# A change to a kernel

A Trainium2 kernel in raw Bass for eight cores. Each change is traced through the code before it is run; then its result is given, and at the end why.

## The inputs

The reference program's inputs, by name, type and shape, before any split over the cores:

~~~text
L0_attn_x: float32 [4, 2048, 2048]
L0_attn_g_norm: float32 [2048]
L0_attn_Wq: float32 [2048, 2048]
L0_attn_Wkv: float32 [2048, 256]
L0_attn_Wout: float32 [2048, 2048]
L0_attn_g_out: float32 [2048]
L0_ffn_w_gate: float32 [8192, 2048]
L0_ffn_w_up: float32 [8192, 2048]
L0_ffn_w_down: float32 [2048, 8192]
~~~

## The kernel

This version passes the check below. Parts that the changes do not touch are left out, as marked.

~~~python
import itertools
import numpy as np
import ml_dtypes
from contextlib import ExitStack
import concourse.bass as bass
import concourse.mybir as mybir
from concourse.bass_utils import run_bass_kernel_spmd
F32 = mybir.dt.float32
BF16 = mybir.dt.bfloat16
I32 = mybir.dt.int32
F8 = mybir.dt.float8e4
AF = mybir.ActivationFunctionType
ALU = mybir.AluOpType
AX = mybir.AxisListType
BF = ml_dtypes.bfloat16
EPS = 1e-5
D, S, SA, I = 2048, 1024, 2048, 8192
DC, H, TT, TA, AC = 16, 16, 8, 16, 64
NSL = 128
SL_A, SL_B, SL_C, SL_D = 32, 28, 64, 24
N1 = SL_A + SL_B + SL_C + SL_D
KD = N1 - NSL
ND = 64 - KD
OT = 29
NKEEP, NRING = 6, 3
VALUES_AT = ((), (), (0,), (1,), (2,), (3,), (4, 5), (6,), (7,), (8,), (9,), (10, 11), (12,), (13,), (14,), (15,))
NW, NG, QG = 8, 8, 8
NY = 9
NLATE = 8
GLATE = 6
NTER = 64 - NLATE
NRES = 24
GRES = NRES // 8
MAGIC = 12582912.0
C_FW = float(np.float32(1.0) / np.float32(np.sqrt(np.float32(I))))
class Seq:
    def __init__(self, sem):
        self.sem, self.n = sem, 0
    def at(self, inst):
        inst.then_inc(self.sem, 1)
        self.n += 1
        return self.n
def build_program():
    nc = bass.Bass("TRN2", target_bir_lowering=False)
    def din(name, shape, dt=F32):
        return nc.dram_tensor(name, list(shape), dt, kind="ExternalInput").ap()
# ... lines 47 to 52 left out
    WoutG = din("WoutG", [4, 128, 4, D])
    WgT = din("WgT", [AC, 128, D])
    WuT = din("WuT", [AC, 128, D])
    WdT = din("WdT", [AC, 128, D])
    IDN = din("IDN", [128, 128], BF16)
    IDN32 = din("IDN32", [128, 128], F32)
    H128 = din("H128", [128, 128], BF16)
    H64x2 = din("H64x2", [128, 128], BF16)
    OUT = nc.dram_tensor("OUT", [S, D], F32, kind="ExternalOutput").ap().rearrange(
        "(t p) d -> t p d", p=128)
    s_scr = nc.dram_tensor("s_scr", [S, D], F32).ap().rearrange("(t p) d -> t p d", p=128)
    z1_scr = nc.dram_tensor("z1_scr", [NW, AC, 128, 256], BF16).ap()
    z1_rd = z1_scr.rearrange("w a (z q) f -> w (a z) q f", z=2)
    wd_scr = nc.dram_tensor("wd_scr", [128, AC, D], F8).ap()
    es = ExitStack()
    with es:
        def sbt(nm, shp, dt, st=es):
            return st.enter_context(nc.sbuf_tensor(nm, shp, dt))
        def sbt_top(nm, shp, dt, st=es):
            return st.enter_context(nc.sbuf_tensor(nm, shp, dt, side="right"))
        def pst(nm, shp, dt, st=es):
            return st.enter_context(nc.psum_tensor(nm, shp, dt))
        def sem(nm):
            return es.enter_context(nc.semaphore(nm))
        def sems(nm, n):
            return [sem(f"{nm}{i}") for i in range(n)]
# ... lines 79 to 110 left out
        sid = sbt("sid", [128, 128], BF16, ph)
# ... lines 112 to 139 left out
        qn = sbt("qn", [128, 3, 512], BF16, pa)
# ... lines 141 to 156 left out
        ktp = pst("ktp", [128, 1024], BF16, pp)
        qp = [pst(f"qp{i}", [128, 512], F32, pp) for i in range(3)]
        qtp = pst("qtp", [128, 1024], BF16, pp)
# ... lines 160 to 218 left out
        var_rdy, std_rdy, nb_rdy, xab_rdy, xn_rdy = (sem("var_rdy"), sem("std_rdy"), sem("nb_rdy"),
                                                     sem("xab_rdy"), sem("xn_rdy"))
        xtr, xtr_ev, kv_mm, k_ev, v_ev, k_sq, k_tr, k_trev = (sem("xtr"), sem("xtr_ev"), sem("kv_mm"), sem("k_ev"),
                                                              sem("v_ev"), sem("k_sq"), sem("k_tr"), sem("k_trev"))
        k_std, k_sc = sem("k_std"), sem("k_sc")
        i_q, i_tr, i_trev, i_dg, i_bc, i_ai = (sem("i_q"), sem("i_tr"), sem("i_trev"), sem("i_dg"), sem("i_bc"),
                                               sem("i_ai"))
        q_mm, q_sq, q_ss, q_std, q_n, q_tr, q_trev = (sem("q_mm"), sem("q_sq"), sem("q_ss"), sem("q_std"),
                                                      sem("q_n"), sem("q_tr"), sem("q_trev"))
        s_mm, s_exp, a_use, av_mm, av_ev, o_tr, o_trev = (sem("s_mm"), sem("s_exp"), sem("a_use"), sem("av_mm"),
                                                          sem("av_ev"), sem("o_tr"), sem("o_trev"))
# ... lines 230 to 234 left out
        st_z1 = sems("st_z1", 2)
        ld_wk = sems("ld_wk", NKEEP)
        ld_wd, wd_abs, wd_sum, wd_bc, wd_thr = (sems("ld_wd", 3), sem("wd_abs"), sem("wd_sum"), sem("wd_bc"),
                                                sem("wd_thr"))
        wd_sgn, wd_q, st_wd = sem("wd_sgn"), sem("wd_q"), sems("st_wd", 2)
        ld_wd8, ld_z1 = sems("ld_wd8", NG), sems("ld_z1", 3)
        z2_mm, z2_ev, z_q, z_s2 = sem("z2_mm"), sem("z2_ev"), sem("z_q"), sem("z_s2")
        ld_wl, wl_sgn, wl_q = sems("ld_wl", 3), sem("wl_sgn"), sem("wl_q")
        zm_rdy, zm_mm, zs_rdy, zs_mm = sem("zm_rdy"), sem("zm_mm"), sem("zs_rdy"), sem("zs_mm")
        t_ev, d_use, d_mm, d_silu, d_mul, o_rdy = (sem("t_ev"), sem("d_use"), sem("d_mm"), sem("d_silu"),
                                                  sem("d_mul"), sem("o_rdy"))
        ld_sx, st_o = sems("ld_sx", 2), sems("st_o", 2)
        def end_stage(eng):
            eng.drain().then_inc(stage_end, 1)
        def begin_stage(eng, k):
            eng.wait_ge(stage_end, 5 * k)
        def wd_items(oc):
            if oc < OT:
                return range(ND * oc // OT, ND * (oc + 1) // OT)
            if OT < oc < 63:
                return range(ND + NTER * (oc - OT - 1) // (62 - OT), ND + NTER * (oc - OT) // (62 - OT))
            return range(0)
        sum_slabs = [*range(5, NRES), *range(28, ND), 24, 25, 26, 27, 0, 1, 2, 3, 4]
        ternary_slabs = [24, 25, 26, 27, *range(NRES), *range(28, 8 * GLATE), *range(8 * GLATE + NLATE, AC)]
        def ring_place(n):
            if n < ND - NKEEP:
                return n
            if ND <= n < ND + NRING:
                return n - NKEEP - NRING
            return n - NKEEP - NKEEP - NRING if n >= ND + NRING + NKEEP else -1
        def kept_place(n):
            return n - ND + NKEEP if n < ND else n - ND - NRING
        def wd_tile(n):
            return wdraw[:, ring_place(n) % 3, :] if ring_place(n) >= 0 else wdk[:, kept_place(n), :]
        def wait_wd(eng, n):
            if ring_place(n) >= 0:
                eng.wait_ge(ld_wd[ring_place(n) % 3], 16 * (ring_place(n) // 3 + 1))
            else:
                eng.wait_ge(ld_wk[kept_place(n)], 16)
        def stored_place(j):
            return j if j < 4 else j - NRES if j >= 4 + NRES else -1
        def slabs_a(i):
            return range(SL_A * i // TA, SL_A * (i + 1) // TA)
        def slabs_b(u):
            return range(SL_A + SL_B * u // 32, SL_A + SL_B * (u + 1) // 32)
        def slabs_c(h):
            k0 = SL_A + SL_B
            return range(k0 + SL_C * h // H, k0 + SL_C * (h + 1) // H)
        def slabs_d(t):
            k0 = SL_A + SL_B + SL_C
            return range(k0 + 6 + 3 * t, k0 + 9 + 3 * t) if 0 <= t < 6 else range(k0, k0 + 6) if t < 0 else range(0)
        def slab_of(k):
            if k >= N1 - 4:
                return (0, 1, 64, 65)[k % 4]
            return k + 2 if k < 62 else k + 4
        def on_act(k):
            return k < SL_A or k >= SL_A + SL_B + SL_C or (k < SL_A + SL_B and k % 2 == 0)
        act_count = list(itertools.accumulate(int(on_act(k)) for k in range(N1)))
        dve_count = [k + 1 - n for k, n in enumerate(act_count)]
        def slab_out(k):
            n = slab_of(k)
            return wabs[:, n:n + 1] if n < NSL else wdabs[:, n - NSL:n - NSL + 1]
        def wait_slab_used(eng, k):
            if on_act(k):
                eng.wait_ge(m_act, act_count[k])
            else:
                eng.wait_ge(m_dve, dve_count[k])
        def wait_slab(eng, k):
            eng.wait_ge(ld_ring[k % 4], 16 * (k // 4 + 1))
        def sync_prog(sync):
            def ldslab(k):
                if k >= 4:
                    wait_slab_used(sync, k - 4)
                sync.dma_start(out=wraw[:, k % 4, :], in_=(WgT, WuT, WdT)[slab_of(k) // 64][slab_of(k) % 64 if slab_of(k) < NSL else slab_of(k) - NSL + ND]).then_inc(ld_ring[k % 4], 16)
            def ldx(i):
                if i >= 3:
                    if i - 3 < TT:
                        sync.wait_ge(i_q, i - 2)
                    else:
                        sync.wait_ge(xab_rdy, i - 2)
                sync.dma_start(out=xt[:, i % 3, :], in_=x_own[i] if i < TT else x_oth[i - TT]
                               ).then_inc(ld_x[i % 3], 16)
            ldx(0)
            sync.dma_start(out=sid[:], in_=IDN).then_inc(ld_const, 16)
            sync.dma_start(out=sid32[:], in_=IDN32).then_inc(ld_const, 16)
            sync.dma_start(out=sh128[:], in_=H128).then_inc(ld_const, 16)
# ... lines 321 to 342 left out
                        ldslab(k + 3)
                sync.wait_ge(n_rdy, t + 1)
                sync.dma_start(out=s_scr[t], in_=sT[:, t % 2, :]).then_inc(st_s[t % 2], 16)
            end_stage(sync)
            begin_stage(sync, 1)
            def ldgu(oc):
                for mi, w in enumerate((WgT, WuT)):
                    sl = 2 * mi + oc % 2
                    sync.wait_ge(w_q, 2 * (oc - 2) + mi + 1)
                    sync.dma_start(out=wraw[:, sl, :], in_=w[oc]).then_inc(ld_ring[sl], 16)
            def ldwd(k):
                r = ring_place(k)
                if r < 0:
                    sync.dma_start(out=wdk[:, kept_place(k), :], in_=WdT[sum_slabs[k]]).then_inc(ld_wk[kept_place(k)], 16)
                    return
                if 0 <= r - 3 < ND - NKEEP - NRING:
                    sync.wait_ge(wd_abs, r - 2)
                elif r >= 3:
                    held = r - 3 - (ND - NKEEP - NRING)
                    sync.wait_ge(wd_q, (held if held < NRING else held + NKEEP) + 1)
                sync.dma_start(out=wdraw[:, r % 3, :], in_=WdT[sum_slabs[k] if k < ND else ternary_slabs[k - ND]]
                               ).then_inc(ld_wd[r % 3], 16)
            def stz1(oc):
                sync.wait_ge(z_lo, oc + 1)
                sync.dma_start(out=z1_scr[:, oc, :, :].rearrange("w i f -> i w f"),
                               in_=z1st[:, oc % 2, :, :, :].rearrange("p w h t -> p w (h t)")
                               ).then_inc(st_z1[oc % 2], 16)
            ldwd(0)
            ldwd(1)
            for oc in range(AC):
                if oc + 2 < AC:
                    ldgu(oc + 2)
                for k in wd_items(oc):
                    j = k - ND
                    if j >= 0 and stored_place(j) >= 0:
                        b = stored_place(j) % 2
                        sync.wait_ge(wd_q, j + 1)
                        sync.dma_start(out=wd_scr[:, ternary_slabs[j], :], in_=wd8s[:, b, :]).then_inc(st_wd[b], 16)
                    if k + 2 < ND:
                        ldwd(k + 2)
                    elif 1 <= j <= NRING:
                        ldwd(k + NKEEP + NRING - 1)
                    elif j > NKEEP + NRING and j + 2 < NTER:
                        ldwd(k + 2)
                if oc:
                    stz1(oc - 1)
            stz1(AC - 1)
            for b in range(2):
                sync.wait_ge(st_wd[b], 16 * (NTER - NRES) // 2)
                sync.wait_ge(st_z1[b], 16 * 32)
            end_stage(sync)
            begin_stage(sync, 2)
            def ldz1(m):
                if m >= 3:
                    sync.wait_ge(z2_mm, 2 * (m - 3) + 2)
                sync.dma_start(out=z1r[:, m % 3, :, :, :].rearrange("p q h t -> p q (h t)"),
                               in_=z1_rd[m // NG, :, (m % NG) * QG:(m % NG + 1) * QG, :]).then_inc(ld_z1[m % 3], 16)
            for m in range(NW * NG):
                ldz1(m)
                if NG - 1 <= m < NG - 1 + GLATE - GRES:
                    g = m - NG + 1 + GRES
                    sync.dma_start(out=wd8[:, (g - GRES) * QG:(g - GRES + 1) * QG, :],
                                   in_=wd_scr[:, g * QG:(g + 1) * QG, :]).then_inc(ld_wd8[g], 16)
        def gpsimd_prog(gpsimd):
            gpsimd.wait_ge(ld_x[0], 16)
            gpsimd.dma_start(out=wkv[:], in_=WkvG).then_inc(ld_wkv, 16)
            for g in range(4):
                if g < 2:
                    gpsimd.wait_ge(xab_rdy, 5 + 5 * g)
                else:
                    gpsimd.wait_ge(q_mm, 8 * (g - 1))
                gpsimd.dma_start(out=wq[:, g % 2, :, :], in_=WqG[g]).then_inc(ld_wq[g % 2], 16)
            gpsimd.wait_ge(q_mm, 32)
            gpsimd.wait_ge(q_trev, 32)
            gpsimd.dma_start(out=goB[:], in_=g_outB).then_inc(ld_go, 16)
            for g in range(4):
# ... lines 419 to 424 left out
            def ldsx(n):
                c = slice((n % 4) * 512, (n % 4 + 1) * 512)
                gpsimd.dma_start(out=sx[:, n % 2, 0, :], in_=s_scr[n // 4][:, c]).then_inc(ld_sx[n % 2], 16)
                gpsimd.dma_start(out=sx[:, n % 2, 1, :], in_=x_own[n // 4][:, c]).then_inc(ld_sx[n % 2], 16)
            gpsimd.wait_ge(ld_z1[2], 16)
            for i in range(NLATE):
                if i >= 3:
                    gpsimd.wait_ge(wl_q, i - 2)
                gpsimd.dma_start(out=wdr[:, i % 3, :], in_=WdT[8 * GLATE + i]).then_inc(ld_wl[i % 3], 16)
            gpsimd.wait_ge(wl_q, NLATE)
            gpsimd.dma_start(out=wd8e[:], in_=wd_scr[:, AC - QG:AC, :]).then_inc(ld_wd8[NG - 1], 16)
            for b in range(2):
                gpsimd.wait_ge(st_s[b], 16 * (TT // 2))
# ... lines 438 to 448 left out
        def tensor_prog(tensor):
            def mm(out, w, x, start, stop, skip=False):
                return tensor.matmul(out, w, x, start=start, stop=stop, skip_group_check=skip)
# ... lines 452 to 454 left out
            def k_transp(i):
                tensor.wait_ge(k_ev, i + 1)
                if i:
                    tensor.wait_ge(k_trev, i)
                tensor.transpose(ktp[:, 0:128], xab[:, i % 2, 0:128], sid[:]).then_inc(k_tr, 1)
            for i in range(TA):
                tensor.wait_ge(xab_rdy, i + 1)
                for g in range(2):
                    if 2 <= i <= TT + 1:
                        tensor.wait_ge(i_trev, 2 * (i - 2) + g + 1)
                    elif i:
                        tensor.wait_ge(xtr_ev, 2 * (i - 1) + g + 1)
                    for j in range(8):
                        c = g * 8 + j
                        t = tensor.transpose(tp[g][:, j * 128:(j + 1) * 128], xab[:, i % 2, c * 128:(c + 1) * 128],
                                             sid[:])
                    t.then_inc(xtr, 1)
                if i:
# ... lines 473 to 476 left out
                for c in range(DC):
                    lhs = xaT[:, c, i * 128:(i + 1) * 128] if i < TT else xoT[:, i % 2, c, :]
                    t = mm(kvp[:, 0:256], lhs, wkv[:, c, :], c == 0, c == DC - 1)
                t.then_inc(kv_mm, 1)
                if 1 <= i <= TT:
                    r = i - 1
                    tensor.wait_ge(i_q, r + 1)
                    for g in range(2):
                        for j in range(8):
                            c = g * 8 + j
                            t = tensor.transpose(tp[g][:, j * 128:(j + 1) * 128], qb[:, r % 2, c * 128:(c + 1) * 128],
                                                 sid[:])
                        t.then_inc(i_tr, 1)
                    tensor.wait_ge(i_dg, r + 1)
                    if r:
                        tensor.wait_ge(i_ai, r)
                    mm(qp[0][:, 0:128], ones32[:], dg[:], True, True).then_inc(i_bc, 1)
            k_transp(TA - 1)
            def q_transp(u):
                tensor.wait_ge(q_n, u + 1)
                if u:
                    tensor.wait_ge(q_trev, u)
                for j in range(4):
                    t = tensor.transpose(qtp[:, j * 128:(j + 1) * 128], qn[:, u % 3, j * 128:(j + 1) * 128], sid[:])
                t.then_inc(q_tr, 1)
            tensor.wait_ge(i_ai, TT)
            for u in range(32):
                hg, tt = u // 8, u % 8
                if tt == 0:
                    tensor.wait_ge(ld_wq[hg % 2], 16 * (hg // 2 + 1))
                if u >= 3:
                    tensor.wait_ge(q_n, u - 2)
                for c in range(DC):
                    t = mm(qp[u % 3][:, :], xaT[:, c, tt * 128:(tt + 1) * 128], wq[:, hg % 2, c, :],
                           c == 0, c == DC - 1)
                t.then_inc(q_mm, 1)
                if u >= 2:
                    q_transp(u - 2)
            q_transp(30)
            q_transp(31)
            def scores(n):
                h, kc = n // TA, n % TA
                if n >= 2:
                    tensor.wait_ge(s_exp, n - 1)
                for ns in range(2):
                    t = mm(psS[n % 2][:, ns * 512:(ns + 1) * 512], khT[:, kc * 128:(kc + 1) * 128],
                           qhT[:, h, ns * 512:(ns + 1) * 512], True, True)
                t.then_inc(s_mm, 1)
            def values(n):
                h, kc = n // TA, n % TA
                tensor.wait_ge(s_exp, n + 1)
                for b in range(3):
                    if kc == 0 and h:
                        tensor.wait_ge(av_ev, 3 * (h - 1) + b + 1)
                    for j in range(3 if b < 2 else 2):
                        q = 3 * b + j
                        t = mm(pav[b][:, j * 129:(j + 1) * 129], attnU[:, n % 8, q * 128:(q + 1) * 128],
                               vT1[:, kc, 0:129], kc == 0 and j == 0, kc == TA - 1, skip=True)
                    if kc == TA - 1:
                        t.then_inc(av_mm, 1)
                if kc < TA - 1:
                    t.then_inc(a_use, 1)
            def o_transp(h):
                tensor.wait_ge(av_ev, 3 * h + 3)
                if h:
                    tensor.wait_ge(o_trev, h)
                for q in range(TT):
                    t = tensor.transpose(pot[:, q * 128:(q + 1) * 128], oh[:, h % 2, q, :], sid[:])
                t.then_inc(o_tr, 1)
            tensor.wait_ge(k_trev, TA)
            tensor.wait_ge(q_trev, 32)
            scores(0)
            scores(1)
# ... lines 550 to 573 left out
            def chain(oc, mi):
                ps, done = ((pg, g_mm), (pu, u_mm))[mi]
                tensor.wait_ge(w_q, 2 * oc + mi + 1)
                if oc:
                    tensor.wait_ge((g_ev, y_rdy)[mi], oc)
                for c in range(DC):
                    for ns in range(2):
                        t = mm(ps[:, ns * 512:(ns + 1) * 512], wt[:, oc % 2, mi, c, :],
                               iaT[:, c, ns * 512:(ns + 1) * 512], c == 0, c == DC - 1)
                t.then_inc(done, 1)
            def hadamard(oc):
                tensor.wait_ge(y_lo, oc + 1)
                if oc:
                    tensor.wait_ge(z_lo, oc)
                for ns in range(2):
                    cols = slice(ns * 512, (ns + 1) * 512)
                    mm(pz[:, cols], sh128[:], yhi[:, oc % 2, cols], True, False)
                    t = mm(pz[:, cols], sh128[:], ylo[:, oc % 2, cols], False, True)
                t.then_inc(h_mm, 1)
            for oc in range(AC):
                chain(oc, 0)
                if oc > 0:
                    hadamard(oc - 1)
                if oc == OT:
                    tensor.wait_ge(wd_sum, 1)
                    mm(pm[:, 0:1], ones32[:], wsum[:, 2:3], True, True).then_inc(wd_bc, 1)
                chain(oc, 1)
            hadamard(AC - 1)
            end_stage(tensor)
            begin_stage(tensor, 2)
            def second(w, g):
                m = w * NG + g
                tensor.wait_ge(ld_z1[m % 3], 16 * (m // 3 + 1))
                for hb in range(2):
                    if m:
                        tensor.wait_ge(z2_ev, 2 * (m - 1) + hb + 1)
                    ps = pzw[hb][:, :].rearrange("p (q t) -> p q t", q=4)
                    mm(ps, sh64[:], z1r[:, m % 3, 4 * hb:4 * hb + 4, 0, :], True, False)
                    mm(ps, sh64[:], z1r[:, m % 3, 4 * hb:4 * hb + 4, 1, :], False, True).then_inc(z2_mm, 1)
            def max_to_tokens(w):
                tensor.wait_ge(zm_rdy, w + 1)
                mm(pq[w % 2][:, 0:128], zmx[:], sid32[:], True, True).then_inc(zm_mm, 1)
            def scale_to_rows(w):
                tensor.wait_ge(zs_rdy, w + 1)
                mm(pq[w % 2][:, 128:256], ones32[:], zmg[:], True, True).then_inc(zs_mm, 1)
            def down(w, g, half):
                if half == 0:
                    tensor.wait_ge(t_ev, w * NG + g + 1)
                    if w == 0 and GLATE <= g < NG - 1:
                        tensor.wait_ge(wl_q, 8 * (g - GLATE) + 8)
                    elif w == 0 and g >= GRES:
                        tensor.wait_ge(ld_wd8[g], 16)
                ks = range(4 * half, 4 * half + 4)
                by_bank = (g, half) in ((0, 0), (NG - 1, 1))
                for k, n in [(k, n) for n in range(4) for k in ks] if by_bank else [(k, n) for k in ks for n in range(4)]:
                    q = g * QG + k
                    wrow = wd8k[:, q, :] if q < NRES else wd8[:, q - NRES, :] if q < AC - QG else wd8e[:, q - AC + QG, :]
                    if q == 0 and w:
                        tensor.wait_ge(d_silu, 4 * (w - 1) + n + 1)
                    t = mm(pd[:, n * 512:(n + 1) * 512], y2T[:, (w * NG + g) % NY, k, :], wrow[:, n * 512:(n + 1) * 512],
                           q == 0, q == AC - 1)
                    if q == AC - 1:
                        t.then_inc(d_mm, 1)
                if half == 1 and g < NG - 1:
                    t.then_inc(d_use, 1)
            for g in range(NG):
                second(0, g)
            max_to_tokens(0)
            scale_to_rows(0)
            for w in range(NW):
                late = 6 if w == 0 else 0
                if w + 1 < NW and late == 0:
                    second(w + 1, 0)
                for s in range(2 * NG):
                    down(w, s // 2, s % 2)
                    if w + 1 < NW:
                        if 0 <= s + 1 - late < NG:
                            second(w + 1, s + 1 - late)
                        if s == (13 if w == 0 and late > 3 else 11 if w == 0 else 8):
                            max_to_tokens(w + 1)
                        if s == (14 if w == 0 and late > 3 else 12 if w == 0 else 9):
                            scale_to_rows(w + 1)
        def vector_prog(vector):
            vq = Seq(vsem)
            def after(n):
                vector.wait_ge(vsem, n)
            vector.memset(ones32[:], 1.0).then_inc(ones_rdy, 1)
            vector.memset(nmag[:], -MAGIC)
            vector.memset(epsB[:, 0:1], EPS)
            vector.memset(epsB[:, 1:2], EPS * EPS)
            vector.memset(epsB[:, 2:3], 1e-12 / 16.0)
            vector.memset(epsB[:, 3:4], 1e-12 / 4096.0).then_inc(ones_rdy, 1)
            vector.memset(vT1[:, :, 128:129], 1.0)
            vector.wait_ge(ld_const, 80)
            def moments(i):
                p = i % 2
                vector.wait_ge(ld_x[i % 3], 16 * (i // 3 + 1))
                for c in range(4):
                    n = vq.at(vector.bn_stats(stats6[:, p, c, :], xt[:, i % 3, c * 512:(c + 1) * 512]))
                after(n)
                if i >= 2:
                    vector.wait_ge(nb_rdy, i - 1)
                    vector.wait_ge(std_rdy, i - 1)
                vector.bn_aggr(stats2[:, p, :], stats6[:, p, :, :]).then_inc(var_rdy, 1)
            def rscales(i):
                p = i % 2
                vector.wait_ge(std_rdy, i + 1)
                if i >= 2:
                    vector.wait_ge(xab_rdy, i - 1)
                    vector.wait_ge(xn_rdy, min(i - 1, TT))
                after(vq.at(vector.reciprocal(rstd[:, p, :], sqv[:, p, :])))
                vector.tensor_scalar(nbias[:, p, :], rstd[:, p, :], stats2[:, p, 0:1], -1.0, ALU.mult, ALU.mult
                                     ).then_inc(nb_rdy, 1)
            def quantize(i):
                b = i % 2
                xs = xt[:, i % 3, :]
                vector.wait_ge(xn_rdy, i + 1)
                after(vq.at(vector.tensor_reduce(amaxv[:], xs, AX.X, ALU.max, apply_absolute_value=True)))
                after(vq.at(vector.tensor_scalar_max(amaxv[:], amaxv[:], EPS)))
                n = vq.at(vector.tensor_scalar_mul(ainv_all[:, i:i + 1], amaxv[:], 1.0 / 128.0))
# ... lines 694 to 703 left out
            def x_evict(i):
                for g in range(2):
                    dst = xaT[:, g * 8:g * 8 + 8, i * 128:(i + 1) * 128] if i < TT else xoT[:, i % 2, g * 8:g * 8 + 8, :]
                    vector.wait_ge(xtr, 2 * i + g + 1)
                    if i - 2 >= TT:
                        vector.wait_ge(kv_mm, i - 1)
                    vector.tensor_mul(dst, tp[g][:, :].rearrange("p (c t) -> p c t", c=8),
                                      gT[:, g * 8:g * 8 + 8].rearrange("p (c o) -> p c o", o=1).broadcast_to([128, 8, 128])
                                      ).then_inc(xtr_ev, 1)
            def kv_evict(i):
                vector.wait_ge(kv_mm, i + 1)
                vector.wait_ge(xtr, 2 * i + 2)
                vector.tensor_copy(xab[:, i % 2, 0:128], kvp[:, 0:128]).then_inc(k_ev, 1)
                vector.tensor_copy(vT1[:, i, 0:128], kvp[:, 128:256]).then_inc(v_ev, 1)
            def k_evict(i):
                vector.wait_ge(k_tr, i + 1)
                vector.tensor_copy(khT[:, i * 128:(i + 1) * 128], ktp[:, 0:128]).then_inc(k_trev, 1)
            def a_evict(i):
                vector.wait_ge(i_bc, i + 1)
                vector.tensor_copy(aivB[:, i * 128:(i + 1) * 128], qp[0][:, 0:128]).then_inc(i_ai, 1)
# ... lines 724 to 741 left out
            def slab_sum(k):
                wait_slab(vector, k)
                vector.tensor_reduce(slab_out(k), wraw[:, k % 4, :], AX.X, ALU.add, apply_absolute_value=True
                                     ).then_inc(m_dve, 1)
# ... lines 746 to 765 left out
            def o_evict(h):
                vector.wait_ge(o_tr, h + 1)
                vector.tensor_copy(qhT[:, h, :], pot[:, :]).then_inc(o_trev, 1)
# ... lines 769 to 813 left out
            vector.wait_ge(m_bc, 1)
            after(vq.at(vector.tensor_scalar(mB[:, 0:2], pwo[0][:, 0:2], 1.0 / (I * D), EPS, ALU.mult, ALU.max)))
            vector.tensor_scalar_mul(thrB[:, 0:2], mB[:, 0:2], 0.5)
            vector.wait_ge(i_ai, TT)
# ... lines 818 to 822 left out
            def tern(oc):
                for mi in range(2):
                    sl = 2 * mi + oc % 2
                    vector.wait_ge(w_sgn, 2 * oc + mi + 1)
                    if oc >= 2:
                        vector.wait_ge((g_mm, u_mm)[mi], oc - 1)
                    vector.scalar_tensor_tensor(wt[:, oc % 2, mi, :, :], wraw[:, sl, :], thrB[:, mi:mi + 1],
                                                wsg[:, mi, :], ALU.is_gt, ALU.min, saturate=False).then_inc(w_q, 1)
            def y_low(oc):
                vector.wait_ge(y_hi, oc + 1)
                if oc >= 2:
                    vector.wait_ge(h_mm, oc - 1)
                vector.tensor_sub(ylo[:, oc % 2, :], yv[:], yhi[:, oc % 2, :]).then_inc(y_lo, 1)
            def z_low(oc):
                vector.wait_ge(z_hi, oc + 1)
                if oc >= 2:
                    vector.wait_ge(st_z1[oc % 2], 16 * (oc // 2))
                pzw3 = pz[:, :].rearrange("p (w f) -> p w f", w=NW)
                vector.tensor_sub(z1st[:, oc % 2, :, 1, :], pzw3, z1st[:, oc % 2, :, 0, :]).then_inc(z_lo, 1)
            def ternary_down(items):
                for k in items:
                    if k >= ND:
                        j = k - ND
                        vector.wait_ge(wd_sgn, j + 1)
                        s = stored_place(j)
                        if s >= 2:
                            vector.wait_ge(st_wd[s % 2], 16 * (s // 2))
                        if 4 <= j <= NRING + NKEEP:
                            vector.wait_ge(wd_q, j)
                        vector.scalar_tensor_tensor(wd8s[:, s % 2, :] if s >= 0 else wd8k[:, ternary_slabs[j], :], wd_tile(k),
                                                    thrB[:, 2:3], wdsg[:, j % 2, :], ALU.is_gt, ALU.min, saturate=False
                                                    ).then_inc(wd_q, 1)
            tern(0)
            for oc in range(AC):
                b = oc % 2
                if oc:
                    y_low(oc - 1)
                if oc + 1 < AC:
                    tern(oc + 1)
                if oc == OT:
                    vector.wait_ge(wd_abs, ND)
                    vector.tensor_reduce(wsum[:, 2:3], wdabs[:], AX.X, ALU.add).then_inc(wd_sum, 1)
                vector.wait_ge(g_mm, oc + 1)
                if oc >= 2:
                    vector.wait_ge(g_silu, oc - 1)
                vector.tensor_mul(gs[:, b, :], pg[:, :], aivB[:]).then_inc(g_ev, 1)
                if oc == OT:
                    vector.wait_ge(wd_bc, 1)
                    after(vq.at(vector.tensor_scalar(mB[:, 2:3], pm[:, 0:1], 1.0 / (I * D), EPS, ALU.mult, ALU.max)))
                    vector.tensor_scalar_mul(md128[:], mB[:, 2:3], 1.0 / 128.0)
                    vector.tensor_scalar_mul(thrB[:, 2:3], mB[:, 2:3], 0.5).then_inc(wd_thr, 1)
# ... lines 874 to 881 left out
                ternary_down(wd_items(oc)[1:])
            y_low(AC - 1)
            z_low(AC - 1)
            end_stage(vector)
            begin_stage(vector, 2)
            def zmax(w, g):
                vector.wait_ge(z2_ev, 2 * (w * NG + g) + 2)
                rows = z2[:, g, :].rearrange("p (q t) -> p t q", q=QG)
                if g == 0:
                    vq.at(vector.tensor_reduce(zmx[:], rows, AX.X, ALU.max, apply_absolute_value=True))
                else:
                    after(vq.n)
                    after(vq.at(vector.tensor_reduce(zmg[:], rows, AX.X, ALU.max, apply_absolute_value=True)))
                    t = vector.tensor_max(zmx[:], zmx[:], zmg[:])
                    if g == NG - 1:
                        t.then_inc(zm_rdy, 1)
                    else:
                        vq.at(t)
            def scales(w):
                vector.wait_ge(zm_mm, w + 1)
                after(vq.at(vector.tensor_reduce(zm1[:], pq[w % 2][:, 0:128], AX.X, ALU.max)))
                after(vq.at(vector.tensor_mul(zm1[:], zm1[:], amu[:, w:w + 1])))
                after(vq.at(vector.tensor_scalar_max(zt2[:, w:w + 1], zm1[:], EPS)))
                after(vq.at(vector.reciprocal(zr[:], zt2[:, w:w + 1])))
                after(vq.at(vector.tensor_mul(zsc[:, w % 2:w % 2 + 1], zr[:], amu128[:, w:w + 1])))
                vector.tensor_scalar_mul(zmg[:], sid32[:], zsc[:, w % 2:w % 2 + 1]).then_inc(zs_rdy, 1)
                vector.tensor_mul(s2md[:, w:w + 1], zt2[:, w:w + 1], md128[:]).then_inc(z_s2, 1)
                vector.wait_ge(zs_mm, w + 1)
            def quant(w, g):
                rows = z2[:, g, :].rearrange("p (q t) -> p q t", q=QG)
                scale = pq[w % 2][:, 128:256].rearrange("p (o t) -> p o t", o=1).broadcast_to([128, QG, 128])
                after(vq.at(vector.tensor_mul(rows, rows, scale)))
                vector.tensor_scalar(z2[:, g, :], z2[:, g, :], 127.0, MAGIC, ALU.min, ALU.add).then_inc(z_q, 1)
            def residual(n):
                vector.wait_ge(d_silu, n + 1)
                vector.wait_ge(ld_sx[n % 2], 32 * (n // 2 + 1))
                vector.tensor_mul(sx[:, n % 2, 0, :], sx[:, n % 2, 0, :], sil[:, n % 3, :]).then_inc(d_mul, 1)
                vector.wait_ge(d_mul, n + 1)
                vector.tensor_add(sx[:, n % 2, 1, :], sx[:, n % 2, 1, :], sx[:, n % 2, 0, :]).then_inc(o_rdy, 1)
            def ternary_late(i):
                vector.wait_ge(wl_sgn, i + 1)
                vector.scalar_tensor_tensor(wd8[:, 8 * GLATE - NRES + i, :], wdr[:, i % 3, :], thrB[:, 2:3], wsl[:],
                                            ALU.is_gt, ALU.min, saturate=False).then_inc(wl_q, 1)
            zmax(0, 0)
            zmax(0, 1)
            zmax(0, 2)
            ternary_late(0)
            zmax(0, 3)
            zmax(0, 4)
            ternary_late(1)
            zmax(0, 5)
            zmax(0, 6)
            zmax(0, 7)
            scales(0)
            quant(0, 0)
            quant(0, 1)
            ternary_late(2)
            quant(0, 2)
            quant(0, 3)
            ternary_late(3)
            quant(0, 4)
            quant(0, 5)
            ternary_late(4)
            quant(0, 6)
            ternary_late(5)
            quant(0, 7)
            ternary_late(6)
            zmax(1, 0)
            ternary_late(7)
            zmax(1, 1)
            zmax(1, 2)
            zmax(1, 3)
            zmax(1, 4)
            zmax(1, 5)
            zmax(1, 6)
            zmax(1, 7)
            scales(1)
            for g in range(NG):
                quant(1, g)
                if g == 2:
                    residual(0)
                    residual(1)
            for w in range(1, NW + 1):
# ... lines 965 to 973 left out
                if w + 1 < NW:
# ... lines 975 to 977 left out
                    for g in range(NG):
                        quant(w + 1, g)
        def scalar_prog(scalar):
            def slab_sum(k, dump):
                wait_slab(scalar, k)
                if k:
                    scalar.wait_ge(m_act, act_count[k] - 1)
                scalar.activation(dump[:], wraw[:, k % 4, :], AF.Abs, accum_out=slab_out(k)).then_inc(m_act, 1)
            def deviation(i):
                p = i % 2
                scalar.wait_ge(var_rdy, i + 1)
                if i >= 2:
                    scalar.wait_ge(nb_rdy, i - 1)
                scalar.activation(sqv[:, p, 0:1], stats2[:, p, 1:2], AF.Sqrt, bias=epsB[:, 0:1])
                scalar.activation(sqv[:, p, 1:2], stats2[:, p, 1:2], AF.Sqrt, bias=epsB[:, 1:2], scale=1.0 + EPS
                                  ).then_inc(std_rdy, 1)
            def normalize(i):
                p, xs = i % 2, xt[:, i % 3, :]
                scalar.wait_ge(nb_rdy, i + 1)
                if i >= 2:
                    scalar.wait_ge(k_tr, i - 1)
                scalar.activation(xab[:, p, :], xs, AF.Identity, bias=nbias[:, p, 1:2], scale=rstd[:, p, 1:2]
                                  ).then_inc(xab_rdy, 1)
                if i < TT:
                    scalar.wait_ge(xab_rdy, i + 1)
                    scalar.activation(xs, xs, AF.Identity, bias=nbias[:, p, 0:1], scale=rstd[:, p, 0:1]
                                      ).then_inc(xn_rdy, 1)
# ... lines 1005 to 1016 left out
                        scalar.wait_ge(i_tr, 2 * (i - 1) + g + 1)
                        scalar.copy(iaT[:, g * 8:g * 8 + 8, (i - 1) * 128:i * 128],
                                    tp[g][:, :].rearrange("p (c t) -> p c t", c=8)).then_inc(i_trev, 1)
                scalar.wait_ge(v_ev, i + 1)
                if i:
                    scalar.wait_ge(k_sq, i)
                scalar.activation(ksqd[:], kvp[:, 0:128], AF.Square, accum_out=kss[:, i:i + 1]).then_inc(k_sq, 1)
                for k in ks[1:]:
                    slab_sum(k, dumpA)
            scalar.wait_ge(k_sq, TA)
            scalar.activation(ksc[:], kss[:], AF.Sqrt, bias=epsB[:, 2:3], scale=1.0 / 16.0).then_inc(k_std, 1)
            def q_evict(u):
                hg, tt = u // 8, u % 8
                scalar.wait_ge(q_tr, u + 1)
                scalar.copy(qhT[:, hg * 4:hg * 4 + 4, tt * 128:(tt + 1) * 128],
                            qtp[:, 0:512].rearrange("p (h t) -> p h t", h=4)).then_inc(q_trev, 1)
            for u in range(32):
                p = u % 2
                if u >= 3:
                    q_evict(u - 3)
                scalar.wait_ge(q_mm, u + 1)
                if u >= 2:
                    scalar.wait_ge(q_ss, u - 1)
                scalar.activation(qsq[:, p, :], qp[u % 3][:, :], AF.Square).then_inc(q_sq, 1)
                scalar.wait_ge(q_ss, u + 1)
                if u >= 2:
                    scalar.wait_ge(q_n, u - 1)
                scalar.activation(qsd[:, p, :], qss[:, p, :], AF.Sqrt, bias=epsB[:, 3:4], scale=1.0 / 16.0
                                  ).then_inc(q_std, 1)
                for k in slabs_b(u):
                    if on_act(k):
# ... lines 1048 to 1051 left out
            for n in range(H * TA):
                scalar.wait_ge(s_mm, n + 1)
                if n >= 8:
                    m = n - 8
                    if m % TA == TA - 1:
                        scalar.wait_ge(av_mm, 3 * (m // TA) + 3)
                    else:
                        scalar.wait_ge(a_use, (TA - 1) * (m // TA) + m % TA + 1)
                scalar.activation(attnU[:, n % 8, :], psS[n % 2][:, :], AF.Exp, scale=ksc[:, n % TA:n % TA + 1]
# ... lines 1061 to 1080 left out
            def sign(oc):
                for mi in range(2):
                    sl = 2 * mi + oc % 2
                    scalar.wait_ge(ld_ring[sl], 16 * (N1 // 4 + oc // 2))
                    if oc:
                        scalar.wait_ge(w_q, 2 * (oc - 1) + mi + 1)
                    scalar.activation(wsg[:, mi, :], wraw[:, sl, :], AF.Sign, bias=thrB[:, mi:mi + 1]
                                      ).then_inc(w_sgn, 1)
            def y_high(oc):
                scalar.wait_ge(y_rdy, oc + 1)
                if oc >= 2:
                    scalar.wait_ge(h_mm, oc - 1)
                scalar.copy(yhi[:, oc % 2, :], yv[:]).then_inc(y_hi, 1)
            def z_high(oc):
                scalar.wait_ge(h_mm, oc + 1)
                if oc >= 2:
                    scalar.wait_ge(st_z1[oc % 2], 16 * (oc // 2))
                scalar.copy(z1st[:, oc % 2, :, 0, :], pz[:, :].rearrange("p (w f) -> p w f", w=NW)).then_inc(z_hi, 1)
            sign(0)
            for oc in range(AC):
# ... lines 1101 to 1104 left out
                for k in wd_items(oc):
                    wait_wd(scalar, k)
                    if k < ND:
                        if k:
                            scalar.wait_ge(wd_abs, k)
                        scalar.activation(wdsg[:, 0, :], wd_tile(k), AF.Abs, accum_out=wdabs[:, KD + k:KD + k + 1]
                                          ).then_inc(wd_abs, 1)
                    else:
                        j = k - ND
                        if j == 0:
                            scalar.wait_ge(wd_thr, 1)
                            scalar.wait_ge(wd_abs, ND)
                        if j >= 2:
                            scalar.wait_ge(wd_q, j - 1)
                        scalar.activation(wdsg[:, j % 2, :], wd_tile(k), AF.Sign, bias=thrB[:, 2:3]
                                          ).then_inc(wd_sgn, 1)
# ... lines 1121 to 1124 left out
                if oc:
                    z_high(oc - 1)
            y_high(AC - 1)
            z_high(AC - 1)
            end_stage(scalar)
            begin_stage(scalar, 2)
            def silus(w):
                scalar.wait_ge(z_s2, w + 1)
                for n in range(4 * w, 4 * w + 4):
                    scalar.wait_ge(d_mm, n + 1)
                    if n >= 3:
                        scalar.wait_ge(d_mul, n - 2)
                    scalar.activation(sil[:, n % 3, :], pd[:, (n % 4) * 512:(n % 4 + 1) * 512], AF.Silu,
                                      scale=s2md[:, w:w + 1]).then_inc(d_silu, 1)
            def t_evict(w, g):
                m = w * NG + g
                scalar.wait_ge(z_q, m + 1)
                if m >= NY:
                    used = m - NY
                    if used % NG == NG - 1:
                        scalar.wait_ge(d_mm, 4 * (used // NG + 1))
                    else:
                        scalar.wait_ge(d_use, (NG - 1) * (used // NG) + used % NG + 1)
                scalar.activation(y2T[:, m % NY, :, :], z2[:, g, :].rearrange("p (q t) -> p q t", q=QG), AF.Identity,
                                  bias=nmag[:, 0:1]).then_inc(t_ev, 1)
            def z_evict(w, g):
                m = w * NG + g
                for hb in range(2):
                    scalar.wait_ge(z2_mm, 2 * m + hb + 1)
                    if w:
                        scalar.wait_ge(t_ev, m - NG + 1)
                    scalar.copy(z2[:, g, hb * 512:(hb + 1) * 512], pzw[hb][:, :]).then_inc(z2_ev, 1)
            def sign_late(i):
                scalar.wait_ge(ld_wl[i % 3], 16 * (i // 3 + 1))
                if i:
                    scalar.wait_ge(wl_q, i)
                scalar.activation(wsl[:], wdr[:, i % 3, :], AF.Sign, bias=thrB[:, 2:3]).then_inc(wl_sgn, 1)
            z_evict(0, 0)
            z_evict(0, 1)
            sign_late(0)
            z_evict(0, 2)
            z_evict(0, 3)
            sign_late(1)
            z_evict(0, 4)
            z_evict(0, 5)
            z_evict(0, 6)
            sign_late(2)
            z_evict(0, 7)
            t_evict(0, 0)
            t_evict(0, 1)
            sign_late(3)
            t_evict(0, 2)
            t_evict(0, 3)
            sign_late(4)
            t_evict(0, 4)
            t_evict(0, 5)
            sign_late(5)
            t_evict(0, 6)
            sign_late(6)
            t_evict(0, 7)
            sign_late(7)
            z_evict(1, 0)
            z_evict(1, 1)
            z_evict(1, 2)
            z_evict(1, 3)
            z_evict(1, 4)
            z_evict(1, 5)
            z_evict(1, 6)
            z_evict(1, 7)
            for w in range(NW):
                if w == 0:
                    scalar.wait_ge(wl_q, NLATE)
                elif w + 1 < NW:
                    for g in range(NG):
                        z_evict(w + 1, g)
                if 0 < w < NW - 1:
                    for g in range(NG):
                        t_evict(w + 1, g)
                elif w == 0:
                    for g in range(3):
                        t_evict(1, g)
                silus(w)
                if w == 0:
                    for g in range(3, NG):
                        t_evict(1, g)
        block = es.enter_context(nc.Block())
        block.tensor(tensor_prog)
# ... lines 1212 to 1216 left out
def _hadamard(n):
    h = np.array([[1.0]], dtype=np.float32)
    while h.shape[0] < n:
        h = np.block([[h, h], [h, -h]])
    return h.astype(np.float32)
def _slabs(w):
    w = np.asarray(w, np.float32).reshape(AC, 128, DC, 128)
    return np.ascontiguousarray(w.transpose(0, 3, 2, 1)).reshape(AC, 128, D)
def _down_rows(w):
    w = np.asarray(w, np.float32).reshape(D, AC, 2, 64)
    return np.ascontiguousarray(w.transpose(3, 1, 2, 0)).reshape(64, 128, D)
def kernel(L0_attn_x, L0_attn_g_norm, L0_attn_Wq, L0_attn_Wkv, L0_attn_Wout,
           L0_attn_g_out, L0_ffn_w_gate, L0_ffn_w_up, L0_ffn_w_down):
    X = np.ascontiguousarray(np.asarray(L0_attn_x, dtype=np.float32))
# ... lines 1231 to 1261 left out
~~~

## The check

Each version is built for the chip and then run in the instruction-level simulator with its race detector on. The run must end, and the outputs must be finite and agree with the reference within bounds. A version can fail by a data race, a semaphore race, a deadlock, NaN or inf, wrong values, a read of memory that it has not written, or a refusal by the build. The simulator fills memory that was never written with NaN and refuses most reads of bytes that still belong to an earlier tile.

## Change 1, to the kernel above

~~~diff
--- before.py
+++ after.py
@@ -21,7 +21,7 @@
 N1 = SL_A + SL_B + SL_C + SL_D
 KD = N1 - NSL
 ND = 64 - KD
-OT = 29
+OT = 27
 NKEEP, NRING = 6, 3
 VALUES_AT = ((), (), (0,), (1,), (2,), (3,), (4, 5), (6,), (7,), (8,), (9,), (10, 11), (12,), (13,), (14,), (15,))
 NW, NG, QG = 8, 8, 8
@@ -248,22 +248,37 @@
             eng.drain().then_inc(stage_end, 1)
         def begin_stage(eng, k):
             eng.wait_ge(stage_end, 5 * k)
+        def ternary_count(x):
+            n = NRING + 2 * NKEEP
+            return 2 * x if 2 * x <= n else n + (NTER - n) * (2 * x - n) // (2 * (62 - OT) - n)
         def wd_items(oc):
             if oc < OT:
                 return range(ND * oc // OT, ND * (oc + 1) // OT)
             if OT < oc < 63:
-                return range(ND + NTER * (oc - OT - 1) // (62 - OT), ND + NTER * (oc - OT) // (62 - OT))
+                return range(ND + ternary_count(oc - OT - 1), ND + ternary_count(oc - OT))
             return range(0)
         sum_slabs = [*range(5, NRES), *range(28, ND), 24, 25, 26, 27, 0, 1, 2, 3, 4]
-        ternary_slabs = [24, 25, 26, 27, *range(NRES), *range(28, 8 * GLATE), *range(8 * GLATE + NLATE, AC)]
+        loaded = [*range(28, 8 * GLATE), *range(8 * GLATE + NLATE, AC)]
+        ternary_slabs = [24, 25, 26]
+        for pair in zip((27, 0, 1, 2, 3, 4), loaded):
+            ternary_slabs += pair
+        for pair in itertools.zip_longest(range(5, NRES), loaded[NKEEP:]):
+            ternary_slabs += [slab for slab in pair if slab is not None]
+        stored = [j for j in range(NTER) if ternary_slabs[j] >= NRES]
+        kept = {NRING + 2 * i: i for i in range(NKEEP)}
         def ring_place(n):
-            if n < ND - NKEEP:
-                return n
-            if ND <= n < ND + NRING:
-                return n - NKEEP - NRING
-            return n - NKEEP - NKEEP - NRING if n >= ND + NRING + NKEEP else -1
+            if n < ND:
+                return n if n < ND - NKEEP else -1
+            j = n - ND
+            if j < NRING:
+                return ND - NKEEP - NRING + j
+            return -1 if j in kept else ND - NKEEP + len([i for i in range(NRING, j) if i not in kept])
         def kept_place(n):
-            return n - ND + NKEEP if n < ND else n - ND - NRING
+            return n - ND + NKEEP if n < ND else kept[n - ND]
+        ring_items = [n for n in range(ND + NTER) if ring_place(n) >= 0]
+        ring_loads = [n for n in ring_items if not ND <= n < ND + NRING]
+        def ring_holder(n):
+            return max([i for i in ring_items if ring_place(i) == ring_place(n) - 3], default=-1)
         def wd_tile(n):
             return wdraw[:, ring_place(n) % 3, :] if ring_place(n) >= 0 else wdk[:, kept_place(n), :]
         def wait_wd(eng, n):
@@ -272,7 +287,7 @@
             else:
                 eng.wait_ge(ld_wk[kept_place(n)], 16)
         def stored_place(j):
-            return j if j < 4 else j - NRES if j >= 4 + NRES else -1
+            return stored.index(j) if j in stored else -1
         def slabs_a(i):
             return range(SL_A * i // TA, SL_A * (i + 1) // TA)
         def slabs_b(u):
@@ -355,11 +370,11 @@
                 if r < 0:
                     sync.dma_start(out=wdk[:, kept_place(k), :], in_=WdT[sum_slabs[k]]).then_inc(ld_wk[kept_place(k)], 16)
                     return
-                if 0 <= r - 3 < ND - NKEEP - NRING:
-                    sync.wait_ge(wd_abs, r - 2)
-                elif r >= 3:
-                    held = r - 3 - (ND - NKEEP - NRING)
-                    sync.wait_ge(wd_q, (held if held < NRING else held + NKEEP) + 1)
+                held = ring_holder(k)
+                if held >= ND:
+                    sync.wait_ge(wd_q, held - ND + 1)
+                elif held >= 0:
+                    sync.wait_ge(wd_abs, held + 1)
                 sync.dma_start(out=wdraw[:, r % 3, :], in_=WdT[sum_slabs[k] if k < ND else ternary_slabs[k - ND]]
                                ).then_inc(ld_wd[r % 3], 16)
             def stz1(oc):
@@ -380,10 +395,9 @@
                         sync.dma_start(out=wd_scr[:, ternary_slabs[j], :], in_=wd8s[:, b, :]).then_inc(st_wd[b], 16)
                     if k + 2 < ND:
                         ldwd(k + 2)
-                    elif 1 <= j <= NRING:
-                        ldwd(k + NKEEP + NRING - 1)
-                    elif j > NKEEP + NRING and j + 2 < NTER:
-                        ldwd(k + 2)
+                    for n in ring_loads:
+                        if j >= 1 and ring_holder(n) == k - 1:
+                            ldwd(n)
                 if oc:
                     stz1(oc - 1)
             stz1(AC - 1)
@@ -494,10 +508,10 @@
             k_transp(TA - 1)
             def q_transp(u):
                 tensor.wait_ge(q_n, u + 1)
-                if u:
-                    tensor.wait_ge(q_trev, u)
+                if u >= 2:
+                    tensor.wait_ge(q_trev, u - 1)
                 for j in range(4):
-                    t = tensor.transpose(qtp[:, j * 128:(j + 1) * 128], qn[:, u % 3, j * 128:(j + 1) * 128], sid[:])
+                    t = tensor.transpose(qtp[:, (u % 2 * 4 + j) * 128:(u % 2 * 4 + j + 1) * 128], qn[:, u % 3, j * 128:(j + 1) * 128], sid[:])
                 t.then_inc(q_tr, 1)
             tensor.wait_ge(i_ai, TT)
             for u in range(32):
@@ -641,7 +655,7 @@
             max_to_tokens(0)
             scale_to_rows(0)
             for w in range(NW):
-                late = 6 if w == 0 else 0
+                late = 6 if w == 0 else 3 if w == 1 else 0
                 if w + 1 < NW and late == 0:
                     second(w + 1, 0)
                 for s in range(2 * NG):
@@ -649,9 +663,9 @@
                     if w + 1 < NW:
                         if 0 <= s + 1 - late < NG:
                             second(w + 1, s + 1 - late)
-                        if s == (13 if w == 0 and late > 3 else 11 if w == 0 else 8):
+                        if s == 8 + late - late // 6:
                             max_to_tokens(w + 1)
-                        if s == (14 if w == 0 and late > 3 else 12 if w == 0 else 9):
+                        if s == 9 + late - late // 6:
                             scale_to_rows(w + 1)
         def vector_prog(vector):
             vq = Seq(vsem)
@@ -847,7 +861,7 @@
                         s = stored_place(j)
                         if s >= 2:
                             vector.wait_ge(st_wd[s % 2], 16 * (s // 2))
-                        if 4 <= j <= NRING + NKEEP:
+                        if s < 0 and j <= 15:
                             vector.wait_ge(wd_q, j)
                         vector.scalar_tensor_tensor(wd8s[:, s % 2, :] if s >= 0 else wd8k[:, ternary_slabs[j], :], wd_tile(k),
                                                     thrB[:, 2:3], wdsg[:, j % 2, :], ALU.is_gt, ALU.min, saturate=False
@@ -925,21 +939,21 @@
             zmax(0, 0)
             zmax(0, 1)
             zmax(0, 2)
-            ternary_late(0)
             zmax(0, 3)
             zmax(0, 4)
-            ternary_late(1)
             zmax(0, 5)
             zmax(0, 6)
             zmax(0, 7)
+            ternary_late(0)
             scales(0)
             quant(0, 0)
             quant(0, 1)
+            ternary_late(1)
+            quant(0, 2)
             ternary_late(2)
-            quant(0, 2)
             quant(0, 3)
+            quant(0, 4)
             ternary_late(3)
-            quant(0, 4)
             quant(0, 5)
             ternary_late(4)
             quant(0, 6)
@@ -1029,7 +1043,7 @@
                 hg, tt = u // 8, u % 8
                 scalar.wait_ge(q_tr, u + 1)
                 scalar.copy(qhT[:, hg * 4:hg * 4 + 4, tt * 128:(tt + 1) * 128],
-                            qtp[:, 0:512].rearrange("p (h t) -> p h t", h=4)).then_inc(q_trev, 1)
+                            qtp[:, u % 2 * 512:(u % 2 + 1) * 512].rearrange("p (h t) -> p h t", h=4)).then_inc(q_trev, 1)
             for u in range(32):
                 p = u % 2
                 if u >= 3:
@@ -1161,22 +1175,22 @@
                 scalar.activation(wsl[:], wdr[:, i % 3, :], AF.Sign, bias=thrB[:, 2:3]).then_inc(wl_sgn, 1)
             z_evict(0, 0)
             z_evict(0, 1)
-            sign_late(0)
             z_evict(0, 2)
             z_evict(0, 3)
-            sign_late(1)
             z_evict(0, 4)
             z_evict(0, 5)
+            sign_late(0)
             z_evict(0, 6)
-            sign_late(2)
             z_evict(0, 7)
+            sign_late(1)
             t_evict(0, 0)
             t_evict(0, 1)
+            sign_late(2)
+            t_evict(0, 2)
             sign_late(3)
-            t_evict(0, 2)
             t_evict(0, 3)
+            t_evict(0, 4)
             sign_late(4)
-            t_evict(0, 4)
             t_evict(0, 5)
             sign_late(5)
             t_evict(0, 6)
~~~

### Trace

**Step 1. The hunks in order.**
- `OT` goes from 29 to 27: shifts the oc at which down-weight sums end.
- `ternary_count`, `wd_items`, `ternary_slabs`, `stored`, `kept`, `ring_place`, `kept_place`, `ring_holder`, `stored_place`: new order of ternary work over `wdraw`, `wdk`, `wd8s`, `wd8k`; semaphores `ld_wd`, `ld_wk`, `wd_q`, `st_wd`.
- `ldwd` and its callers: waits by holder; loads issued when `ring_holder(n) == k - 1`.
- `q_transp`: waits `q_trev >= u - 1` and writes half `u % 2` of PSUM `qtp`.
- `late` becomes 3 for w == 1; the slots of `max_to_tokens` and `scale_to_rows` become formulas.
- `ternary_down`: the extra `wd_q` wait has a new condition.
- DVE and ACT: `ternary_late` and `sign_late` calls move.
- `q_evict`: reads half `u % 2` of `qtp`.

**Step 2. Are the down-slab lists complete?**
KD = 148 - 128 = 20, ND = 44, NTER = 56. `loaded` is 28..47 and 56..63, 28 slabs. `ternary_slabs` is 24, 25, 26, then six pairs (27,28), (0,29), (1,30), (2,31), (3,32), (4,33), then 19 + 22 more: 3 + 12 + 41 = 56. `sum_slabs[35..37]` are 24, 25, 26 and `[38..43]` are 27, 0, 1, 2, 3, 4. `kept` maps j = 3, 5, 7, 9, 11, 13 to places 0..5, whose slabs are 27, 0, 1, 2, 3, 4. Both agree. `stored` has 4 + 28 = 32 entries, matching the final wait of `16 * (NTER - NRES) // 2` per parity.

`ternary_count`: x = 7 gives 14; x = 8 gives 15 + 41·1//55 = 15; x = 35 gives 15 + 41 = 56. No gap and no overlap.

**Step 3. Can the ring overwrite a live tile or starve?**
j = 0, 1, 2 take places 35, 36, 37. j = 4 takes place 38; its holder is the largest item at place 35, n = 44. At k = 45 sync calls `ldwd(48)`, which waits `wd_q >= 1`, the reader of that slot. A middle item: j = 10 is place 41, holder j = 4, loaded at j = 5 after `wd_q >= 5`. The last: j = 55 is place 84, holder place 81, j = 52, loaded at j = 53. Every load is issued before its consumer's turn and waits for the DVE read, which itself followed the ACT sign. For sums, r = 3 has holder 0 and waits `wd_abs >= 1`, as before. No fault.

**Step 4. Does `wd8k` need more waits?**
The declarations of `wdk` and `wd8k` are left out. The old wait suggests that they may share bytes; with 24 rows of 2 KiB and six tiles of 8 KiB, row s would then lie in tile s // 4. Slab 0 at j = 5 would cover tile 0, read at j = 3: `wait_ge(wd_q, j)` orders it. Slab 4 at j = 13 would cover tile 1, read at j = 5, and slab 5 at j = 15 waits for all through j = 14, past the last kept read at 13. The printed lines are consistent. `wd8s` writes wait `st_wd[s % 2]` for store s - 2.

**Step 5. Do the moved late items deadlock?**
`sign_late(1)` waits `wl_q >= 1`. `ternary_late(0)` sits after `zmax(0, 7)`, which needs `z_evict(0, 7)`, placed before `sign_late(1)` on ACT. `sign_late(2)` needs `ternary_late(1)`, after `quant(0, 1)`; no later ACT item is needed. `sign_late(3)` needs `ternary_late(2)`, after `quant(0, 2)`. `sign_late(4)` needs `ternary_late(3)`, after `quant(0, 4)`. `sign_late(5)` needs `ternary_late(4)`, after `quant(0, 5)`. No cycle.

**Step 6. Does `late = 3` break the PE order?**
For w = 1, `second(2, 0)` comes at s = 2 and `second(2, 7)` at s = 10; `max_to_tokens(2)` comes at 11 and `scale_to_rows(2)` at 12. For w = 0 the formulas give 13 and 14, the old values; for w ≥ 2 they give 8 and 9. `t_evict(2, 7)` needs `d_use` of (1, 6), half 1, at s = 13, which PE reaches after step 12 without needing that eviction. The DVE lines of w ≥ 1 are partly left out; nothing printed closes a cycle.

**Step 7. May PE and ACT meet in `qtp`?**
`qtp = pst("qtp", [128, 1024], BF16, pp)` is 1024 × 2 = 2048 bytes per partition: exactly one bank. PE writes `qtp[:, (u % 2 * 4 + j) * 128 : ...]`, bytes 0..1023 for even u and 1024..2047 for odd u, on all 128 partitions. ACT reads `qtp[:, u % 2 * 512:(u % 2 + 1) * 512]`. The halves have disjoint bytes but share the bank and all four quadrants.

The old wait, `q_trev >= u`, meant that eviction u - 1 had ended before transpose u. The new one, `q_trev >= u - 1`, covers only eviction u - 2. Does another wait order eviction u - 1 against transpose u?

Take u = 5. PE issues `q_mm` for 7, then `q_transp(5)`, which waits `q_n >= 6` and `q_trev >= 4` (evictions 0..3). ACT issues `q_evict(4)` at its iteration 7 (`q_evict(u - 3)`), waiting only `q_tr >= 5`, met by transpose 4. `q_n >= 6` comes from DVE and depends on `q_std` of 5, from ACT iteration 5, before `q_evict(4)`. The PE matmul for 7 waits `q_n >= 5`, also earlier. So neither side waits for the other: ACT may read bytes 0..1023 of the bank while PE writes bytes 1024..2047.

**Step 8. Could timing separate them, or another wait?**
ACT's iteration 6 holds the Square, the Sqrt and, where `on_act`, a slab reduction over 2048 elements, so eviction 4 can start late, while PE finishes the 16 matmuls of unit 7 and turns to transpose 5. At the end `q_transp(30)` and `q_transp(31)` stand next to each other: `q_transp(31)` needs `q_trev >= 30`, eviction 29, after which eviction 30 may run beside it. First trips: `q_transp(0)` and `q_transp(1)` have no `q_trev` wait, so transpose 1 may meet eviction 0. Up to 31 pairs are unordered.

The Trainium skill's PSUM page states that two different engines on the same bank and quadrant collide, even at disjoint columns, and that the hardware does not arbitrate. Byte disjointness therefore does not close this. `qn[:, u % 3]` and `qp[u % 3]` raise no new question, since their `q_n` and `q_mm` waits are unchanged.

**Step 9. Weighing.**
The ring, late and pipeline hunks hold as far as the printed lines go. The split of `qtp` in one bank drops the only wait between ACT's read and PE's next write, in the first stage, before any stage 1 or 2 change runs. The forecast is a PSUM bank conflict between `q_transp(u)` and `q_evict(u - 1)`. The remaining doubt is whether the detector judges by bank or by byte; the check's wording counts bank conflicts.

Verdict before the run: it fails with a data race (chance of passing: 17 in 100).

### Result

The version failed with a data race.

~~~text
PsumBankConflict: PSUM bank conflict (core 0): Activation READ(qtp) and the earlier PE WRITE(qtp) both use PSUM bank 7, partitions 0-31, and nothing orders them: the earlier instruction is PE instruction #736 and engine Activation is only synchronized with PE instructions through #716.
Prior Instruction I-920 :  PE Matmult out=[dt.bfloat16@qtp_set+896:[[1024, 128], [1, 128]]] in=[dt.bfloat16@sid_set:[[128, 128], [1, 128]], dt.bfloat16@qn_set+896:[[1536, 128], [1, 128]]] start_tensor_calc=True stop_tensor_calc=True is_transpose=True tile_size=(128, 128) tile_position=(0, 0)  update:S[q_tr]++1
Current Instruction I-16671 : ACT TensorCopy out=[dt.bfloat16@qhT_set:[[16384, 128], [1024, 4], [1, 128]]] in=[dt.bfloat16@qtp_set:[[1024, 128], [1, 512]]]  update:S[q_trev]++1
~~~

## Trying a fix

Step 7 found this fault: `q_transp` (PE #736, offset 896, the odd half) writes `qtp` in bank 7 while `q_evict` on Activation, synchronized only through #716, reads the even half. A repair must supply two banks; `tp[1]` is idle once `xtr_ev` reaches `2 * TA`.

~~~diff
--- before.py
+++ after.py
@@ -512,7 +512,8 @@
                     tensor.wait_ge(q_trev, u - 1)
                 for j in range(4):
-                    t = tensor.transpose(qtp[:, (u % 2 * 4 + j) * 128:(u % 2 * 4 + j + 1) * 128], qn[:, u % 3, j * 128:(j + 1) * 128], sid[:])
+                    t = tensor.transpose((qtp, tp[1])[u % 2][:, j * 128:(j + 1) * 128], qn[:, u % 3, j * 128:(j + 1) * 128], sid[:])
                 t.then_inc(q_tr, 1)
             tensor.wait_ge(i_ai, TT)
+            tensor.wait_ge(xtr_ev, 2 * TA)
             for u in range(32):
                 hg, tt = u // 8, u % 8
@@ -1044,5 +1045,5 @@
                 scalar.wait_ge(q_tr, u + 1)
                 scalar.copy(qhT[:, hg * 4:hg * 4 + 4, tt * 128:(tt + 1) * 128],
-                            qtp[:, u % 2 * 512:(u % 2 + 1) * 512].rearrange("p (h t) -> p h t", h=4)).then_inc(q_trev, 1)
+                            (qtp, tp[1])[u % 2][:, 0:512].rearrange("p (h t) -> p h t", h=4)).then_inc(q_trev, 1)
             for u in range(32):
                 p = u % 2
~~~

Neighbouring units now use different banks, and `q_trev >= u - 1` orders each rewrite after the eviction of unit u - 2 from the same bank. The added wait orders the first write of `tp[1]` after `x_evict(15)`; its `i_tr` readers were waited for earlier. No PSUM is added. The declaration of `tp` is left out, and the new down-weight order was never reached by the failed run, so a hidden fault there is the main risk. Chance of passing: 80 in 100.

The patched version passed the check.

The pass confirms that two banks close the conflict with `q_trev >= u - 1` kept; the patched version was not run on a chip. It cures the fault and gives up no part of the change: eviction u - 1 may still run beside transpose u. That `tp[1]` is a separate bank rests on a left-out declaration. The need for the added `xtr_ev` wait was not tested alone. `ktp`, behind `k_trev >= TA`, is another candidate for the odd units. The sentence before the diff that a repair must supply two banks holds only if the overlap is to be kept: putting back `tensor.wait_ge(q_trev, u)` would also order the two accesses, and would take back that part of the change.

## Why change 1 failed

The rule is from the Trainium skill's PSUM page: two engines may not use one bank and quadrant at once, even in disjoint columns. Before the change `tensor.wait_ge(q_trev, u)` kept transpose u behind eviction u - 1, so one bank was enough.

On a chip, whenever the accesses overlap in time, the page gives `PSUM_COLLISION` and mostly wrong data for the reader.

The trace in hindsight. Step 7 decided it, and step 8 added the first trips, where transpose 1 may meet eviction 0. The count of 31 pairs in step 8 recounts correctly: evictions 0..30 against transposes 1..31.

Step 6 says "`second(2, 7)` at s = 10"; with `late` = 3, s + 1 - 3 = 7 gives s = 9. The conclusion is untouched. Step 9 says that "the check's wording counts bank conflicts"; the check as printed lists data races and other failures but does not name bank conflicts, so the wording did not support the forecast. The PSUM page did.

Step 4 rested on a guess about left-out declarations, that `wdk` and `wd8k` may share bytes. Step 6 left the DVE lines for w ≥ 1 open.

The failing result settles the doubt of step 9: for two engines in PSUM, the detector judges by bank and partitions, not by byte. The patched version keeps the ring, late and ordering hunks, so the check accepts those as well, though none was run alone.

To carry over. When a PSUM tile is split into alternating halves and the wait between reader and next writer is relaxed, check whether both halves lie in one 2 KiB bank on the same quadrants; disjoint bytes do not allow two engines in at once.
